# A change to a kernel

A Trainium2 kernel in Tile for eight cores. Each change is traced through the code before it is run; then its result is given, and at the end why.

## The inputs

From the reference program:

~~~python
kernel_name = 'mk_adj_resnorm_d2_adj_64_15752b'
def setup_float32(seed: int = 0):
    np.random.seed(seed)
    _w = jnp.asarray
    def _rec_inputs():
        import jax
        import jax.numpy as jnp
        _gk = jax.random.key(0)
        x = -0.0005207 + 1.001 * jax.random.normal(jax.random.fold_in(_gk, 1), (16, 1024, 64), jnp.float32)
        _w = (1.0 + jnp.arange(1024, dtype=jnp.float32)) ** -0.5
        _w = _w / _w.mean()
        _pij = jnp.clip(0.015625 * _w[:, None] * _w[None, :], 0.0, 1.0)
        _a = jax.random.uniform(jax.random.fold_in(_gk, 2), (1024, 1024)) < _pij
        _a = jnp.logical_or(_a, jnp.swapaxes(_a, -1, -2))
        _a = jnp.logical_or(_a, jnp.eye(1024, dtype=bool))
        _af = _a.astype(jnp.float32)
        _af = _af * jax.random.uniform(jax.random.fold_in(_gk, 3), (1024, 1024), jnp.float32, 0.05, 1)
        adj = _af
        return x, adj
    x, adj = _rec_inputs()
    def _L0_gnn_setup():
        import jax, jax.numpy as jnp
        import numpy as np
        B, N, C_IN, C_OUT = (16, 2048, 64, 64)
        key = jax.random.key(0)
        ks = jax.random.split(key, 7)
        scale = 1.0 / np.sqrt(C_IN)
        return {'x': jax.random.normal(ks[0], (B, N, C_IN), dtype=jnp.float32), 'adj': jax.random.uniform(ks[1], (N, N), dtype=jnp.float32), 'Wq': jax.random.normal(ks[2], (C_OUT, C_IN), dtype=jnp.float32) * scale, 'bq': jax.random.normal(ks[3], (C_OUT,), dtype=jnp.float32) * scale, 'Wk': jax.random.normal(ks[4], (C_OUT, C_IN), dtype=jnp.float32) * scale, 'bk': jax.random.normal(ks[5], (C_OUT,), dtype=jnp.float32) * scale, 'Wv': jax.random.normal(ks[6], (C_OUT, C_IN), dtype=jnp.float32) * scale}
    _L0_gnn_all = _L0_gnn_setup()
    _L0_gnn_in = {k: v for k, v in _L0_gnn_all.items() if k in ('Wq', 'bq', 'Wk', 'bk', 'Wv', )}
    del _L0_gnn_all
    def _L1_gnn_setup():
        import jax, jax.numpy as jnp
        import numpy as np
        B, N, IN_SIZE, K, OUT = (32, 2048, 64, 2, 64)
        NUM_MATRICES = 2 * K + 1
        key = jax.random.key(0)
        k1, k2, k3, k4 = jax.random.split(key, 4)
        inputs_and_state = jax.random.normal(k1, (B, N, IN_SIZE), dtype=jnp.float32)
        support0 = jax.random.uniform(k2, (N, N), dtype=jnp.float32) / N
        support1 = jax.random.uniform(k3, (N, N), dtype=jnp.float32) / N
        fan_in, fan_out = (IN_SIZE * NUM_MATRICES, OUT)
        std = 1.414 * np.sqrt(2.0 / (fan_in + fan_out))
        weight = jax.random.normal(k4, (fan_in, fan_out), dtype=jnp.float32) * std
        bias = jnp.zeros((OUT,), dtype=jnp.float32)
        return {'inputs_and_state': inputs_and_state, 'support0': support0, 'support1': support1, 'weight': weight, 'bias': bias}
    _L1_gnn_all = _L1_gnn_setup()
    _L1_gnn_in = {k: v for k, v in _L1_gnn_all.items() if k in ('weight', 'bias', )}
    del _L1_gnn_all
    return {
        "x": x,
        "adj": adj,
        "L0_gnn_Wq": _L0_gnn_in["Wq"],
        "L0_gnn_bq": _L0_gnn_in["bq"],
        "L0_gnn_Wk": _L0_gnn_in["Wk"],
        "L0_gnn_bk": _L0_gnn_in["bk"],
        "L0_gnn_Wv": _L0_gnn_in["Wv"],
        "L1_gnn_weight": _L1_gnn_in["weight"],
        "L1_gnn_bias": _L1_gnn_in["bias"],
    }
def setup_inputs():
    return {k: jnp.asarray(v).astype(jnp.bfloat16) for k, v in setup_float32(0).items()}
~~~

## The kernel

This version passes the check below.

~~~python
from concourse import mybir
import concourse.bass as bass
from concourse.masks import make_identity
F32 = mybir.dt.float32
BF = mybir.dt.bfloat16
ACT = mybir.ActivationFunctionType
ALU = mybir.AluOpType
AX = mybir.AxisListType
def input_shard_spec():
    return {"x": (("core_a", "core_b", "hbm"), None, None)}
def kernel(tc, ins, outs):
    nc = tc.nc
    E = mybir.EngineType
    with (
        tc.tile_pool(name="const", bufs=1) as cp,
        tc.tile_pool(name="data", bufs=1) as dp,
        tc.tile_pool(name="small", bufs=2) as sp,
        tc.tile_pool(name="psM", bufs=1, space=bass.MemoryType.PSUM) as psM,
    ):
        adjT = [dp.tile([128, 8, 4, 128], BF, name=f"adjT{half}") for half in range(2)]
        every = [dp.tile([128, 8, 512], BF, name=f"every{b}") for b in range(2)]
        with (
            tc.collective(replica_groups=[list(range(8))], shared_outs=[adjT[0][:], adjT[1][:], every[0][:], every[1][:]], sems=4) as cc,
            tc.manual_schedule(engines={E.PE, E.DVE, E.Activation}),
        ):
            body(tc, ins, outs, cc, cp, dp, sp, psM, adjT, every)
def body(tc, ins, outs, cc, cp, dp, sp, psM, adjT, every):
    nc = tc.nc
    x, adj = ins["x"], ins["adj"]
    wq, wk, bk, wv = (ins["L0_gnn_" + k] for k in ("Wq", "Wk", "bk", "Wv"))
    w1, b1 = ins["L1_gnn_weight"], ins["L1_gnn_bias"]
    out = outs[0]
    ident = cp.tile([128, 128], BF, name="ident")
    make_identity(nc, ident[:])
    x_sb = dp.tile([128, 2, 8, 64], BF, name="x_sb")
    wqk = cp.tile([64, 3, 64], BF, name="wqk")
    bk_sb = cp.tile([64, 1], BF, name="bk_sb")
    w1_sb = cp.tile([128, 5, 64], BF, name="w1_sb")
    bias_bc = cp.tile([128, 64], BF, name="bias_bc")
    adj_sb = dp.tile([128, 1024], BF, name="adj_sb")
    xv = x.rearrange("b (p t) c -> p b t c", t=8)
    nc.sync.dma_start(out=x_sb[:, 0], in_=xv[:, 0])
    nc.scalar.dma_start(out=wqk[:, 0, :], in_=wq[:, :])
    nc.scalar.dma_start(out=wqk[:, 1, :], in_=wk[:, :])
    nc.scalar.dma_start(out=bk_sb[:, 0:1], in_=bk[:].rearrange("(p f) -> p f", f=1))
    pid = nc.sync.partition_id()
    nc.sync.dma_start(out=adj_sb[:], in_=adj.rearrange("(p t) m -> p t m", t=8)[:, bass.ds(pid, 1), :].rearrange("p t m -> p (t m)"))
    nc.sync.dma_start(out=x_sb[:, 1], in_=xv[:, 1])
    nc.sync.dma_start(out=wqk[:, 2, :], in_=wv[:, :])
    nc.scalar.preload_act_table_set("natural_log_exp_and_others")
    w1v = w1.rearrange("(k c) o -> c k o", c=64)
    nc.gpsimd.dma_start(out=w1_sb[0:64], in_=w1v)
    nc.gpsimd.dma_start(out=w1_sb[64:128], in_=w1v)
    nc.gpsimd.dma_start(out=bias_bc[:], in_=b1[:].rearrange("(f c) -> f c", f=1).broadcast_to([128, 64]))
    cen = cp.tile([128, 128], BF, name="cen")
    nc.vector.memset(cen[:], 0.0)
    nc.vector.memset(cen[0:64, 0:64], -1.0 / 64)
    nc.vector.memset(cen[64:128, 64:128], -1.0 / 64)
    ones2 = cp.tile([128, 128], BF, name="ones2")
    nc.vector.memset(ones2[:], 0.0)
    nc.vector.memset(ones2[0:64, 0:64], 1.0 / 64)
    nc.vector.memset(ones2[64:128, 64:128], 1.0 / 64)
    onesblk = cp.tile([128, 2], BF, name="onesblk")
    nc.vector.memset(onesblk[:], 0.0)
    nc.vector.memset(onesblk[0:64, 0:1], 1.0 / 64)
    nc.vector.memset(onesblk[64:128, 1:2], 1.0 / 64)
    eps = cp.tile([128, 1], F32, name="eps")
    nc.vector.memset(eps[:], 1e-5)
    wvblk = cp.tile([128, 128], BF, name="wvblk")
    nc.vector.memset(wvblk[:], 0.0)
    w3blk = cp.tile([128, 3, 128], BF, name="w3blk")
    nc.vector.memset(w3blk[:], 0.0)
    nc.vector.tensor_add(cen[:], cen[:], ident[:])
    at = cp.tile([128, 128], BF, name="at")
    dvec = cp.tile([128, 1], F32, name="dvec")
    xt = [dp.tile([128, 512], BF, name=f"xt{b}") for b in range(2)]
    gt = [dp.tile([128, 1024], BF, name=f"gt{b}") for b in range(2)]
    v_sb = dp.tile([128, 8, 2, 64], BF, name="v_sb")
    negm = cp.tile([128, 16], F32, name="negm")
    ssum = cp.tile([128, 16], F32, name="ssum")
    rsum = cp.tile([128, 16], F32, name="rsum")
    Ex = dp.tile([128, 16, 1024], BF, name="Ex")
    us = dp.tile([128, 16, 64], BF, name="us")
    u_sb = dp.tile([128, 2, 8, 64], F32, name="u_sb")
    slot = dp.tile([128, 2, 512], BF, name="slot")
    P = {}
    def bank(tag, dtype=F32, shape=(128, 512)):
        return psM.tile(list(shape), dtype, name=tag)
    def transpose_x(b, pst):
        P["xt"] = pst
        for i in range(4):
            nc.tensor.transpose(pst[:, i, :], x_sb[:, b, 2 * i : 2 * i + 2, :].rearrange("p h c -> p (h c)"), ident[:])
    def xt_out(b):
        nc.vector.tensor_copy(xt[b][:], P["xt"][:].rearrange("a t p -> a (t p)"))
    def g_mm(b, h, psg):
        P["g", h] = psg
        nc.tensor.matmul(psg[:], lhsT=at[64 * h : 64 * h + 64, :], rhs=xt[b][64 * h : 64 * h + 64, :], start=True, stop=True)
    def g_out_act(b, h, lo, hi):
        nc.scalar.activation(gt[b][:, 512 * h + lo : 512 * h + hi], P["g", h][:, lo:hi], ACT.Identity, bias=dvec[:, 0:1])
    def g_out_dve(b, h, lo, hi):
        nc.vector.tensor_scalar(gt[b][:, 512 * h + lo : 512 * h + hi], P["g", h][:, lo:hi], dvec[:, 0:1], None, op0=ALU.add)
    def v_mm(b, tag):
        psv = P["v"] = bank(tag)
        for i in range(4):
            nc.tensor.matmul(psv[:, 128 * i : 128 * i + 128], lhsT=xt[b][:, 128 * i : 128 * i + 128], rhs=wvblk[:], start=True, stop=True, skip_group_check=True)
    def v_out(b):
        nc.scalar.copy(v_sb[:, :, b], P["v"][:].rearrange("p (t c) -> p t c", c=64))
    S = {}
    def s_mm(k):
        b, t = divmod(k, 8)
        S[k] = ps = psS.tile([128, 1024], F32, name="S")
        col = 512 * (t % 2) + 128 * (t // 2)
        for h in range(2):
            hs = slice(64 * h, 64 * h + 64)
            nc.tensor.matmul(ps[:, 512 * h : 512 * h + 512], lhsT=gt[b][hs, col : col + 128], rhs=xt[b][hs, :], start=True, stop=True)
    def s_max(k):
        nc.vector.tensor_reduce(negm[:, k : k + 1], S[k][:], axis=AX.X, op=ALU.max, negate=True)
    def s_exp(k):
        nc.scalar.activation(Ex[:, k, :], S[k][:], ACT.Exp, bias=negm[:, k : k + 1], accum_out=ssum[:, k : k + 1])
    with tc.tile_pool(name="ps0", bufs=1, space=bass.MemoryType.PSUM) as ps0:
        t0 = [ps0.tile([128, 4, 128], BF, name="b0"), *(ps0.tile([128, 512], F32, name=f"b{k}") for k in range(1, 6))]
        transpose_x(0, t0[0])
        xt_out(0)
        psw = t0[1]
        for h in range(2):
            hs = slice(64 * h, 64 * h + 64)
            nc.tensor.matmul(psw[hs, 0:128], lhsT=wqk[:, 1], rhs=wqk[:, 0].unsqueeze(1).broadcast_to([64, 2, 64]), start=True, stop=True, skip_group_check=True)
        nc.vector.tensor_copy(at[:], psw[:, 0:128])
        g_mm(0, 0, t0[4])
        g_mm(0, 1, t0[5])
        for h in range(2):
            hs = slice(64 * h, 64 * h + 64)
            nc.tensor.matmul(psw[hs, 192:193], lhsT=wqk[:, 0], rhs=bk_sb[:], start=True, stop=True, skip_group_check=True)
        nc.vector.tensor_copy(dvec[:], psw[:, 192:193])
        g_out_dve(0, 0, 0, 256)
        g_out_act(0, 1, 0, 256)
        g_out_dve(0, 0, 256, 512)
        for half in range(2):
            pt = bank(("mm", "acc")[half], BF, (128, 4, 128))
            for t in range(4):
                nc.tensor.transpose(pt[:, t, :], adj_sb[:, 4 * half + t :: 8], ident[:])
            nc.scalar.copy(slot[:, half], pt[:].rearrange("m t n -> m (t n)"))
            if half == 0:
                g_out_act(0, 1, 256, 512)
            inc = cc.remote_dma_broadcast_einops(adjT[half][:].rearrange("m r t n -> m r (t n)"), slot[:, half], remote_sem=cc.sems[half], repeat="R p f -> S p R f")
            cc.wait_inc(cc.sems[half], inc, acquire=[adjT[half][:]])
    psS_cm = tc.tile_pool(name="psS", bufs=3, space=bass.MemoryType.PSUM, reuse_waits="tile")
    psS = psS_cm.__enter__()
    s_mm(0)
    s_max(0)
    s_mm(1)
    s_exp(0)
    def wv_mm():
        psw2 = P["wv"] = bank("mm")
        for h in range(2):
            hs = slice(64 * h, 64 * h + 64)
            nc.tensor.matmul(psw2[hs, 0:64], lhsT=wqk[:, 2], rhs=cen[0:64, 0:64], start=True, stop=True, skip_group_check=True)
    def wv_out():
        for h in range(2):
            hs = slice(64 * h, 64 * h + 64)
            nc.scalar.copy(wvblk[hs, hs], P["wv"][hs, 0:64])
    wv_mm()
    wv_out()
    s_mm(2)
    w3 = cp.tile([128, 3, 64], F32, name="w3")
    w24 = cp.tile([128, 64], F32, name="w24")
    nc.gpsimd.tensor_add(w24[:], w1_sb[:, 2], w1_sb[:, 4])
    nc.gpsimd.tensor_add(w3[:, 0], w24[:], w24[:])
    nc.gpsimd.tensor_add(w3[:, 1], w1_sb[:, 1], w1_sb[:, 3])
    nc.gpsimd.tensor_sub(w3[:, 2], w1_sb[:, 0], w24[:])
    for h in range(2):
        hs = slice(64 * h, 64 * h + 64)
        nc.gpsimd.tensor_add(w3[hs, 2], w3[hs, 2], ident[hs, hs])
    w3m = cp.tile([128, 4], F32, name="w3m")
    bias_c = cp.tile([128, 64], BF, name="bias_c")
    def w3_means():
        nc.vector.tensor_reduce(w3m[:, 0:3], w3[:], axis=AX.X, op=ALU.add)
        nc.vector.tensor_reduce(w3m[:, 3:4], bias_bc[:], axis=AX.X, op=ALU.add)
        nc.vector.tensor_scalar_mul(w3m[:], w3m[:], 1.0 / 64)
        for k in range(3):
            for h in range(2):
                hs = slice(64 * h, 64 * h + 64)
                nc.gpsimd.tensor_scalar(w3blk[hs, k, hs], w3[hs, k], w3m[hs, k : k + 1], None, op0=ALU.subtract)
        nc.gpsimd.tensor_scalar(bias_c[:], bias_bc[:], w3m[:, 3:4], None, op0=ALU.subtract)
    ob = [dp.tile([128, 8, 64], BF, name=f"o{b}") for b in range(2)]
    biasb = bias_c[:].unsqueeze(1).broadcast_to([128, 8, 64])
    def w3_mm(dst, lhs, k, start):
        for i in range(4):
            nc.tensor.matmul(dst[:, 128 * i : 128 * i + 128], lhsT=lhs[:, 128 * i : 128 * i + 128], rhs=w3blk[:, k], start=start and i == 0, stop=False, skip_group_check=True)
    def a_blk(tn, tm):
        return adjT[tm // 4][:, tn, tm % 4, :]
    def u_mm(b, half, tag):
        if half == 0:
            P["u", b] = bank(tag)
        for tn in range(8):
            for tm in range(4 * half, 4 * half + 4):
                nc.tensor.matmul(P["u", b][:, 64 * tn : 64 * tn + 64], lhsT=a_blk(tn, tm), rhs=v_sb[:, tm, b], start=tn == 0 and tm == 0, stop=tm == 7, skip_group_check=True)
    def u_out(b):
        nc.scalar.copy(u_sb[:, b].rearrange("p t c -> p (t c)"), P["u", b][:])
    def recip(lo, hi):
        nc.vector.reciprocal(rsum[:, lo:hi], ssum[:, lo:hi])
    def us_pool(k):
        nc.gpsimd.tensor_scalar(us[:, k], u_sb[:, k // 8, k % 8], rsum[:, k : k + 1], None, op0=ALU.mult)
    def hop(dst, rhs, tms, tns, start):
        for k, tn in enumerate(tns):
            for tm in tms:
                nc.tensor.matmul(dst[:, 64 * k : 64 * k + 64], lhsT=a_blk(tn, tm), rhs=rhs[:, tm], start=start and k == 0 and tm == 0, stop=tm == 7, skip_group_check=True)
    def ln2(b, pv, lo, hi):
        n = hi - lo
        sq2 = sp.tile([128, n, 64], F32, name=f"sq2_{n}")
        ss = sp.tile([128, n], F32, name=f"ss_{n}")
        l2 = sp.tile([128, n], F32, name=f"l2_{n}")
        rs2 = sp.tile([128, n], F32, name=f"rs2_{n}")
        pv = pv.rearrange("p (t c) -> p t c", c=64)
        nc.scalar.activation(sq2[:], pv, ACT.Square)
        yield
        nc.vector.tensor_reduce(ss[:], sq2[:], axis=AX.X, op=ALU.add)
        nc.scalar.activation(l2[:], ss[:], ACT.Ln, bias=eps[:, 0:1], scale=1.0 / 64)
        nc.scalar.activation(rs2[:], l2[:], ACT.Exp, scale=-0.5)
        yield
        nc.vector.tensor_tensor(ob[b][:, lo:hi], pv, rs2[:].unsqueeze(2).broadcast_to([128, n, 64]), op=ALU.mult)
        send(b, lo, hi)
        yield
    ov = out.rearrange("(r b) (p t) c -> b p r (t c)", b=2, t=8)
    def send(b, lo, hi):
        if hi < 8:
            return
        inc = cc.remote_dma_broadcast_einops(every[b][:], ob[b][:].rearrange("p t c -> p (t c)"), remote_sem=cc.sems[2 + b], repeat="R p f -> S p R f")
        cc.wait_inc(cc.sems[2 + b], inc, acquire=[every[b][:]])
    sq0 = dp.tile([128, 512], BF, name="sq0")
    lv0 = dp.tile([128, 512], F32, name="lv0")
    rs0 = dp.tile([128, 512], F32, name="rs0")
    xn0 = dp.tile([128, 512], BF, name="xn0")
    z20 = dp.tile([128, 8, 64], BF, name="z20")
    a0 = dp.tile([128, 8, 64], BF, name="a0")
    z20f = z20[:].rearrange("p t c -> p (t c)")
    a0f = a0[:].rearrange("p t c -> p (t c)")
    def av0(lo, hi):
        if lo == 0:
            P["acc0"] = bank("mm")
            nc.tensor.matmul(P["acc0"][:], lhsT=cen[:], rhs=xt[0][:], start=True, stop=False, skip_group_check=True)
        for k in range(lo, hi):
            for h in range(2):
                nc.tensor.matmul(P["acc0"][64 * h : 64 * h + 64, :], lhsT=us[:, k], rhs=Ex[:, k, 512 * h : 512 * h + 512], start=False, stop=k == 7, skip_group_check=True)
    def var0_mm():
        P["var0"] = bank("acc")
        nc.tensor.matmul(P["var0"][:], lhsT=ones2[:], rhs=sq0[:], start=True, stop=True)
    def rstd0_act():
        nc.scalar.activation(lv0[:], P["var0"][:], ACT.Ln, bias=eps[:, 0:1])
        nc.scalar.activation(rs0[:], lv0[:], ACT.Exp, scale=-0.5)
    def z20_mm():
        P["z20"] = bank("mm")
        w3_mm(P["z20"], xn0, 0, True)
    def a0_mm(part):
        if part == 0:
            P["a0"] = bank("acc")
            w3_mm(P["a0"], xn0, 1, True)
        hop(P["a0"][:, 256 * part : 256 * part + 256], z20, range(8), range(4 * part, 4 * part + 4), False)
    def y0_mm(part):
        if part == 0:
            P["y0"] = bank("mm")
            nc.tensor.matmul(P["y0"][:], lhsT=ident[:], rhs=biasb, start=True, stop=False, skip_group_check=True)
            w3_mm(P["y0"], xn0, 2, False)
        hop(P["y0"][:, 256 * part : 256 * part + 256], a0, range(8), range(4 * part, 4 * part + 4), False)
    def nop():
        pass
    def us_pools(lo, hi):
        for k in range(lo, hi):
            us_pool(k)
    fill = [
        (lambda: (transpose_x(1, bank("acc", BF, (128, 4, 128))), v_mm(0, "mm")), lambda: v_out(0), lambda: xt_out(1)),
        (lambda: v_mm(1, "acc"), lambda: v_out(1), nop),
        (lambda: u_mm(0, 0, "mm"), nop, w3_means),
        (lambda: g_mm(1, 0, bank("acc")), nop, lambda: g_out_dve(1, 0, 0, 512)),
        (lambda: g_mm(1, 1, bank("acc")), lambda: g_out_act(1, 1, 0, 512), lambda: recip(0, 4)),
        (lambda: u_mm(0, 1, "mm"), lambda: u_out(0), lambda: us_pools(0, 4)),
        (lambda: u_mm(1, 0, "acc"), nop, lambda: (recip(4, 6), us_pools(4, 6))),
        (lambda: u_mm(1, 1, "acc"), lambda: u_out(1), lambda: (recip(6, 8), us_pools(6, 8))),
        (lambda: av0(0, 4), nop, nop),
        (lambda: av0(4, 8), lambda: nc.scalar.activation(sq0[:], P["acc0"][:], ACT.Square), nop),
        (var0_mm, rstd0_act, lambda: nc.vector.tensor_tensor(xn0[:], P["acc0"][:], rs0[:], op=ALU.mult)),
        (z20_mm, nop, lambda: (nc.vector.tensor_copy(z20f, P["z20"][:]), recip(8, 11), us_pools(8, 11))),
        (lambda: a0_mm(0), nop, nop),
        (lambda: a0_mm(1), lambda: nc.scalar.copy(a0f, P["a0"][:]), lambda: (recip(11, 13), us_pools(11, 13))),
        (lambda: y0_mm(0), nop, lambda: (recip(13, 14), us_pools(13, 14))),
        (nop, nop, nop),
    ]
    for k in range(16):
        pe, act, dve = fill[k]
        pe()
        act()
        if k + 3 < 16:
            s_mm(k + 3)
        if k + 1 < 16:
            s_max(k + 1)
        dve()
        if k + 1 < 16:
            s_exp(k + 1)
    psS_cm.__exit__(None, None, None)
    with tc.tile_pool(name="psT", bufs=1, space=bass.MemoryType.PSUM, reuse_waits="tile") as psT:
        T = [psT.tile([128, 512], F32, name=f"t{k}") for k in range(6)]
        acc1 = [T[2], T[3]]
        psv, pz2, pz1, pz0 = T[4], T[5], T[0], T[1]
        def av1(k):
            for q in range(2):
                for h in range(2):
                    nc.tensor.matmul(acc1[q][64 * h : 64 * h + 64, 0:256], lhsT=us[:, k], rhs=Ex[:, k, 512 * h + 256 * q : 512 * h + 256 * q + 256], start=False, stop=k == 15, skip_group_check=True)
        for q in range(2):
            nc.tensor.matmul(acc1[q][:, 0:256], lhsT=cen[:], rhs=xt[1][:, 256 * q : 256 * q + 256], start=True, stop=False, skip_group_check=True)
        for k in range(8, 14):
            av1(k)
        for k in (14, 15):
            recip(k, k + 1)
            nc.vector.tensor_scalar(us[:, k], u_sb[:, 1, k - 8], rsum[:, k : k + 1], None, op0=ALU.mult)
            av1(k)
        y0_mm(1)
        yc = dp.tile([128, 2, 256], BF, name="yc")
        sq = dp.tile([128, 2, 256], BF, name="sq")
        for q in range(2):
            nc.vector.tensor_copy(yc[:, 1 - q], acc1[1 - q][:, 0:256])
            nc.scalar.activation(sq[:, q], acc1[q][:, 0:256], ACT.Square)
        for i in range(4):
            nc.tensor.matmul(psv[:, 2 * i : 2 * i + 2], lhsT=sq[:, i // 2, 128 * (i % 2) : 128 * (i % 2) + 128], rhs=onesblk[:], start=True, stop=True, skip_group_check=True)
        ycf = yc[:].rearrange("p q n -> p (q n)")
        for k, pz in enumerate((pz2, pz1, pz0)):
            w3_mm(pz, ycf, k, True)
        lnv = dp.tile([128, 8], F32, name="lnv")
        rstd = dp.tile([128, 8], F32, name="rstd")
        nc.scalar.activation(lnv[:], psv[:, 0:8], ACT.Ln, bias=eps[:, 0:1])
        nc.scalar.activation(rstd[:], lnv[:], ACT.Exp, scale=-0.5)
        l0 = ln2(0, P["y0"][:], 0, 8)
        next(l0)
        z2 = dp.tile([128, 8, 64], BF, name="z2")
        z1 = dp.tile([128, 8, 64], F32, name="z1")
        z0 = dp.tile([128, 8, 64], BF, name="z0")
        def z_out(dst, src, lo, hi):
            nc.vector.tensor_tensor(dst[:, lo:hi], src[:].rearrange("p (t c) -> p t c", c=64)[:, lo:hi], rstd[:, lo:hi].unsqueeze(2).broadcast_to([128, hi - lo, 64]), op=ALU.mult)
        z_out(z2, pz2, 0, 4)
        z_out(z2, pz2, 4, 8)
        pa = [T[2], T[3]]
        lo4, hi4 = range(4), range(4, 8)
        hop(pa[0], z2, lo4, lo4, True)
        hop(pa[1], z2, lo4, hi4, True)
        z_out(z1, pz1, 0, 8)
        hop(pa[0], z2, hi4, lo4, False)
        next(l0)
        a1 = dp.tile([128, 8, 64], BF, name="a1")
        def a1_out(g):
            nc.vector.tensor_tensor(a1[:, 4 * g : 4 * g + 4], pa[g][:, 0:256].rearrange("p (t c) -> p t c", c=64), z1[:, 4 * g : 4 * g + 4], op=ALU.add)
        a1_out(0)
        z_out(z0, pz0, 0, 8)
        hop(pa[1], z2, hi4, hi4, False)
        a1_out(1)
        next(l0)
        py = [T[4], T[5]]
        for g in range(2):
            nc.tensor.matmul(py[g][:, 0:256], lhsT=ident[:], rhs=bias_c[:].unsqueeze(1).broadcast_to([128, 4, 64]), start=True, stop=False, skip_group_check=True)
            hop(py[g], a1, lo4, (lo4, hi4)[g], False)
        l1 = [ln2(1, py[g][:, 0:256], 4 * g, 4 * g + 4) for g in range(2)]
        for g in range(2):
            nc.tensor.matmul(py[g][:, 0:256], lhsT=ident[:], rhs=z0[:, 4 * g : 4 * g + 4], start=False, stop=False, skip_group_check=True)
            hop(py[g], a1, hi4, (lo4, hi4)[g], False)
            for _ in l1[g]:
                pass
    for b in range(2):
        nc.sync.dma_start(out=ov[b][:, 0:4], in_=every[b][:, 0:4])
        (nc.gpsimd if b == 0 else nc.scalar).dma_start(out=ov[b][:, 4:8], in_=every[b][:, 4:8])
~~~

## The check

Each version is built for the chip and then run in the instruction-level simulator with its race detector on. The run must end, and the outputs must be finite and agree with the reference within bounds. A version can fail by a data race, a semaphore race, a deadlock, NaN or inf, wrong values, a read of memory that it has not written, or a refusal by the build. The simulator fills memory that was never written with NaN and refuses most reads of bytes that still belong to an earlier tile. Tile gives a tile its slot at its first write; tiles of one tag take their slots in the order in which the code first writes them, while other ready work may be reordered; a deadlock over slots is found when the kernel is built.

## Change 1, to the kernel above

~~~diff
--- before.py
+++ after.py
@@ -21,7 +21,7 @@
         every = [dp.tile([128, 8, 512], BF, name=f"every{b}") for b in range(2)]
         with (
             tc.collective(replica_groups=[list(range(8))], shared_outs=[adjT[0][:], adjT[1][:], every[0][:], every[1][:]], sems=4) as cc,
-            tc.manual_schedule(engines={E.PE, E.DVE, E.Activation}),
+            tc.manual_schedule(engines={E.PE, E.DVE, E.Activation, E.Pool}),
         ):
             body(tc, ins, outs, cc, cp, dp, sp, psM, adjT, every)
 def body(tc, ins, outs, cc, cp, dp, sp, psM, adjT, every):
@@ -135,7 +135,7 @@
         g_out_dve(0, 0, 0, 256)
         g_out_act(0, 1, 0, 256)
         g_out_dve(0, 0, 256, 512)
-        for half in range(2):
+        def adj_block(half):
             pt = bank(("mm", "acc")[half], BF, (128, 4, 128))
             for t in range(4):
                 nc.tensor.transpose(pt[:, t, :], adj_sb[:, 4 * half + t :: 8], ident[:])
@@ -144,23 +144,22 @@
                 g_out_act(0, 1, 256, 512)
             inc = cc.remote_dma_broadcast_einops(adjT[half][:].rearrange("m r t n -> m r (t n)"), slot[:, half], remote_sem=cc.sems[half], repeat="R p f -> S p R f")
             cc.wait_inc(cc.sems[half], inc, acquire=[adjT[half][:]])
+        adj_block(0)
+        for h in range(2):
+            hs = slice(64 * h, 64 * h + 64)
+            nc.tensor.matmul(psw[hs, 128:192], lhsT=wqk[:, 2], rhs=cen[0:64, 0:64], start=True, stop=True, skip_group_check=True)
+        for h in range(2):
+            hs = slice(64 * h, 64 * h + 64)
+            nc.scalar.copy(wvblk[hs, hs], psw[hs, 128:192])
     psS_cm = tc.tile_pool(name="psS", bufs=3, space=bass.MemoryType.PSUM, reuse_waits="tile")
     psS = psS_cm.__enter__()
     s_mm(0)
     s_max(0)
+    adj_block(1)
     s_mm(1)
     s_exp(0)
-    def wv_mm():
-        psw2 = P["wv"] = bank("mm")
-        for h in range(2):
-            hs = slice(64 * h, 64 * h + 64)
-            nc.tensor.matmul(psw2[hs, 0:64], lhsT=wqk[:, 2], rhs=cen[0:64, 0:64], start=True, stop=True, skip_group_check=True)
-    def wv_out():
-        for h in range(2):
-            hs = slice(64 * h, 64 * h + 64)
-            nc.scalar.copy(wvblk[hs, hs], P["wv"][hs, 0:64])
-    wv_mm()
-    wv_out()
+    v_mm(0, "mm")
+    v_out(0)
     s_mm(2)
     w3 = cp.tile([128, 3, 64], F32, name="w3")
     w24 = cp.tile([128, 64], F32, name="w24")
@@ -189,10 +188,10 @@
             nc.tensor.matmul(dst[:, 128 * i : 128 * i + 128], lhsT=lhs[:, 128 * i : 128 * i + 128], rhs=w3blk[:, k], start=start and i == 0, stop=False, skip_group_check=True)
     def a_blk(tn, tm):
         return adjT[tm // 4][:, tn, tm % 4, :]
-    def u_mm(b, half, tag):
-        if half == 0:
+    def u_mm(b, half, tag, part=None):
+        if half == 0 and part != 1:
             P["u", b] = bank(tag)
-        for tn in range(8):
+        for tn in range(8) if part is None else range(4 * part, 4 * part + 4):
             for tm in range(4 * half, 4 * half + 4):
                 nc.tensor.matmul(P["u", b][:, 64 * tn : 64 * tn + 64], lhsT=a_blk(tn, tm), rhs=v_sb[:, tm, b], start=tn == 0 and tm == 0, stop=tm == 7, skip_group_check=True)
     def u_out(b):
@@ -256,39 +255,40 @@
             P["a0"] = bank("acc")
             w3_mm(P["a0"], xn0, 1, True)
         hop(P["a0"][:, 256 * part : 256 * part + 256], z20, range(8), range(4 * part, 4 * part + 4), False)
-    def y0_mm(part):
+    def y0_mm(part, tns=None):
         if part == 0:
             P["y0"] = bank("mm")
             nc.tensor.matmul(P["y0"][:], lhsT=ident[:], rhs=biasb, start=True, stop=False, skip_group_check=True)
             w3_mm(P["y0"], xn0, 2, False)
-        hop(P["y0"][:, 256 * part : 256 * part + 256], a0, range(8), range(4 * part, 4 * part + 4), False)
+        for tn in tns or range(4):
+            tn += 4 * part
+            hop(P["y0"][:, 64 * tn : 64 * tn + 64], a0, range(8), [tn], False)
     def nop():
         pass
     def us_pools(lo, hi):
         for k in range(lo, hi):
             us_pool(k)
     fill = [
-        (lambda: (transpose_x(1, bank("acc", BF, (128, 4, 128))), v_mm(0, "mm")), lambda: v_out(0), lambda: xt_out(1)),
-        (lambda: v_mm(1, "acc"), lambda: v_out(1), nop),
-        (lambda: u_mm(0, 0, "mm"), nop, w3_means),
-        (lambda: g_mm(1, 0, bank("acc")), nop, lambda: g_out_dve(1, 0, 0, 512)),
-        (lambda: g_mm(1, 1, bank("acc")), lambda: g_out_act(1, 1, 0, 512), lambda: recip(0, 4)),
+        (lambda: transpose_x(1, bank("acc", BF, (128, 4, 128))), nop, lambda: xt_out(1)),
+        (lambda: (g_mm(1, 0, bank("mm")), v_mm(1, "acc")), lambda: v_out(1), lambda: g_out_dve(1, 0, 0, 512)),
+        (lambda: u_mm(0, 0, "mm", 0), nop, nop),
+        (lambda: (g_mm(1, 1, bank("acc")), u_mm(0, 0, "mm", 1)), lambda: g_out_act(1, 1, 0, 512), w3_means),
+        (lambda: u_mm(1, 0, "acc"), nop, lambda: recip(0, 4)),
         (lambda: u_mm(0, 1, "mm"), lambda: u_out(0), lambda: us_pools(0, 4)),
-        (lambda: u_mm(1, 0, "acc"), nop, lambda: (recip(4, 6), us_pools(4, 6))),
-        (lambda: u_mm(1, 1, "acc"), lambda: u_out(1), lambda: (recip(6, 8), us_pools(6, 8))),
-        (lambda: av0(0, 4), nop, nop),
+        (lambda: u_mm(1, 1, "acc"), lambda: u_out(1), lambda: (recip(4, 6), us_pools(4, 6))),
+        (lambda: av0(0, 4), nop, lambda: (recip(6, 8), us_pools(6, 8))),
         (lambda: av0(4, 8), lambda: nc.scalar.activation(sq0[:], P["acc0"][:], ACT.Square), nop),
-        (var0_mm, rstd0_act, lambda: nc.vector.tensor_tensor(xn0[:], P["acc0"][:], rs0[:], op=ALU.mult)),
-        (z20_mm, nop, lambda: (nc.vector.tensor_copy(z20f, P["z20"][:]), recip(8, 11), us_pools(8, 11))),
-        (lambda: a0_mm(0), nop, nop),
-        (lambda: a0_mm(1), lambda: nc.scalar.copy(a0f, P["a0"][:]), lambda: (recip(11, 13), us_pools(11, 13))),
-        (lambda: y0_mm(0), nop, lambda: (recip(13, 14), us_pools(13, 14))),
+        (var0_mm, rstd0_act, nop),
+        (nop, nop, lambda: nc.vector.tensor_tensor(xn0[:], P["acc0"][:], rs0[:], op=ALU.mult)),
+        (z20_mm, nop, lambda: (nc.vector.tensor_copy(z20f, P["z20"][:]), recip(8, 10), us_pools(8, 10))),
+        (lambda: a0_mm(0), nop, lambda: (recip(10, 12), us_pools(10, 12))),
+        (lambda: a0_mm(1), lambda: nc.scalar.copy(a0f, P["a0"][:]), nop),
+        (lambda: y0_mm(0), nop, lambda: (recip(12, 14), us_pools(12, 14))),
         (nop, nop, nop),
     ]
     for k in range(16):
         pe, act, dve = fill[k]
         pe()
-        act()
         if k + 3 < 16:
             s_mm(k + 3)
         if k + 1 < 16:
@@ -296,6 +296,7 @@
         dve()
         if k + 1 < 16:
             s_exp(k + 1)
+        act()
     psS_cm.__exit__(None, None, None)
     with tc.tile_pool(name="psT", bufs=1, space=bass.MemoryType.PSUM, reuse_waits="tile") as psT:
         T = [psT.tile([128, 512], F32, name=f"t{k}") for k in range(6)]
@@ -313,7 +314,7 @@
             recip(k, k + 1)
             nc.vector.tensor_scalar(us[:, k], u_sb[:, 1, k - 8], rsum[:, k : k + 1], None, op0=ALU.mult)
             av1(k)
-        y0_mm(1)
+        y0_mm(1, range(0, 2))
         yc = dp.tile([128, 2, 256], BF, name="yc")
         sq = dp.tile([128, 2, 256], BF, name="sq")
         for q in range(2):
@@ -324,6 +325,7 @@
         ycf = yc[:].rearrange("p q n -> p (q n)")
         for k, pz in enumerate((pz2, pz1, pz0)):
             w3_mm(pz, ycf, k, True)
+        y0_mm(1, range(2, 4))
         lnv = dp.tile([128, 8], F32, name="lnv")
         rstd = dp.tile([128, 8], F32, name="rstd")
         nc.scalar.activation(lnv[:], psv[:, 0:8], ACT.Ln, bias=eps[:, 0:1])
@@ -348,9 +350,9 @@
         def a1_out(g):
             nc.vector.tensor_tensor(a1[:, 4 * g : 4 * g + 4], pa[g][:, 0:256].rearrange("p (t c) -> p t c", c=64), z1[:, 4 * g : 4 * g + 4], op=ALU.add)
         a1_out(0)
-        z_out(z0, pz0, 0, 8)
         hop(pa[1], z2, hi4, hi4, False)
         a1_out(1)
+        z_out(z0, pz0, 0, 8)
         next(l0)
         py = [T[4], T[5]]
         for g in range(2):
@@ -360,8 +362,10 @@
         for g in range(2):
             nc.tensor.matmul(py[g][:, 0:256], lhsT=ident[:], rhs=z0[:, 4 * g : 4 * g + 4], start=False, stop=False, skip_group_check=True)
             hop(py[g], a1, hi4, (lo4, hi4)[g], False)
-            for _ in l1[g]:
-                pass
+            next(l1[g])
+        for _ in range(2):
+            for g in range(2):
+                next(l1[g])
     for b in range(2):
         nc.sync.dma_start(out=ov[b][:, 0:4], in_=every[b][:, 0:4])
         (nc.gpsimd if b == 0 else nc.scalar).dma_start(out=ov[b][:, 4:8], in_=every[b][:, 4:8])
~~~

### Trace

1. The hunks in order.
   - `manual_schedule` gains `E.Pool`.
   - The `adj_block` loop becomes a function: block 0 stays in `ps0`, and block 1 is issued after `s_max(0)`.
   - The `wv` product moves from tag "mm" to `psw[hs, 128:192]`. `v_mm(0, "mm")` and `v_out(0)` replace `wv_mm`/`wv_out`.
   - `u_mm` gains `part`, and `y0_mm` gains `tns`.
   - The `fill` rows are rearranged over tags "mm" and "acc".
   - In the 16-trip loop `act()` moves from before `s_mm` to after `s_exp`.
   - `y0_mm(1)` is split around the `w3_mm` calls.
   - `z_out(z0, ...)` moves below `a1_out(1)`.
   - The `l1` generators are interleaved.

2. `E.Pool` in the schedule list keeps Pool instructions in the order written. The Pool work includes the identity, the weight DMAs, the `w24`/`w3` adds, the `w3blk` subtracts, `us_pools`, and the last output DMA. Does any of it sit before its producer in the text? The `w3` adds follow the `w1_sb` loads, and `w3_means` (trip 3) reads `w3m` after the vector writes on the lines above. `us_pools` needs the loop order and is taken up in step 7.

3. `psw` columns: 0:128 hold `at`, 192:193 hold `dvec`, and 128:192 are new. `psw` is a [128, 512] F32 tile, so 64 more columns fit. The operands `wqk[:, 2]` and `cen[0:64, 0:64]` are written earlier by DMA and by the vector `tensor_add`. `start=True` clears written-bits over the bank on those quadrants, which the Trainium skill's PSUM page says touches bits and not data, and no group there accumulates later. The copies into `wvblk[hs, hs]` come after the memset of `wvblk`. Nothing is broken here.

4. Does `adj_block(1)` outside `ps0` use a closed pool? Its bank is `bank("acc")` from `psM`, and `t0` is touched only through `g_out_act` when `half == 0`. The `adjT[1]` broadcast keeps `cc.sems[1]` and its `wait_inc`, whose acquire precedes the first reader, `u_mm(0, 1, ...)` at trip 5. That closes.

5. Tag rotation, one slot each.
   - "mm": adj 0, v(0), g(1,0) at trip 1, u0 at 2, acc0 at 7, z20 at 11, y0 at 14.
   - "acc": adj 1, transposed x at 0, v(1) at 1, g(1,1) at 3, u1 at 4, var0 at 9, a0 at 12.
   - Is each tile's last reader issued before the next first write? v(0) is read before the loop, and g(1,0) is read in trip 1's `dve`. v(1) is read by trip 1's `act`, g(1,1) by trip 3's `act`, and u0 by trip 5's `act`, before acc0 in trip 7.
   - u1 is read by trip 6's `act`, before var0. acc0 is last read by trip 10's `dve`, before z20 at 11. var0 is read at 9, before a0 at 12. z20 is read at 11, before y0.
   - `P["v"]` is reassigned at trip 1 after `v_out(0)`. No slot cycle is found.

6. The `ssum` reads, given that trip k ends with `s_exp(k+1)`: `recip(0, 4)` at trip 4 has exps 0..4. `recip(4, 6)` at 6 has exps to 6, and `recip(6, 8)` at 7 has exps to 7. `recip(8, 10)` at 11, `recip(10, 12)` at 12 (exps to 12) and `recip(12, 14)` at 14 (exps to 14) are covered too. All have writers above them.

7. Now the moved `act()`. The trip reads `pe()`, `s_mm`, `s_max`, `dve()`, `s_exp`, `act()`. For each row, does the `dve` entry consume what the same row's `act` produces?
   - Trip 1: `v_out(1)` against `g_out_dve(1, 0, ...)`: no link.
   - Trip 3: `g_out_act(1, 1, ...)` against `w3_means`: no link. `gt[1]` is first read by `s_mm(8)` in trip 5, after both halves.
   - Trip 5: `(lambda: u_mm(0, 1, "mm"), lambda: u_out(0), lambda: us_pools(0, 4))`. Here `dve` is `us_pools(0, 4)`, and it now runs before `u_out(0)`.
   - Trip 6: `u_out(1)` against `us_pools(4, 6)`, which reads batch 0 only: no link.
   - Trips 8, 9, 10: `sq0` is used at 9; `rstd0_act` now ends trip 9 and `xn0` stays in trip 10, which accommodates it. Trip 13's `a0f` copy is read at 14.

8. Follow trip 5. `us_pool(k)` for k = 0..3 is `nc.gpsimd.tensor_scalar(us[:, k], u_sb[:, k // 8, k % 8], rsum[:, k : k + 1], ...)`, so it reads `u_sb[:, 0, 0..3]`. The only writer of `u_sb[:, 0]` is `u_out(0)`: `nc.scalar.copy(u_sb[:, b]..., P["u", b][:])`. Is there an earlier call? `u_out(0)` appears once, in this row, and `u_out(1)` follows in trip 6. No memset covers `u_sb`. At the first `us_pool(0)`, no byte of `u_sb` has a writer in program order.

9. Could tracking put the copy first anyway? Dependencies come from the traced order, in which the read precedes the write, so the only edge is write-after-read: the copy waits for the Pool read. Pool being in manual order also keeps the read where it stands. The tile gets its slot at its first write, so this read even precedes that. In the earlier version `act()` preceded `dve()`, and the same row was sound.

10. Consequence: `us[:, 0..3]` would be formed from unwritten `u_sb`, NaN by the simulator's fill, and `av0(0, 4)` would carry it into `acc0`. The unwritten read itself comes first. `us_pools(4, 6)` and later ones follow `u_out(0)` and are fine.

11. The tail. `y0_mm(1, range(0, 2))` and `range(2, 4)` cover tn 4..7 once, all before `ln2(0, P["y0"]...)` is advanced. `z0` is written before the `py` matmuls read it. `T[4]`/`T[5]` are reused after `psv`/`pz2` are read. Each `l1` generator is advanced three times, ends at its third yield, and only g = 1 sends, after g = 0's multiply into `ob[1]`. The `sp` tags have two slots for the two live 4-wide sets. These hold.

12. One fault is certain on every schedule: trip 5 reads `u_sb[:, 0]` before its only write. The forecast is a read of never-written memory, met ahead of any NaN in an output.

Verdict before the run: it reads memory that it has not written, or goes out of bounds (chance of passing: 3 in 100).

### Result

The version read memory that it had not written, or went out of bounds.

~~~text
concourse.bass_interp.WorkerFailure: Worker process crashed during simulation: 1 (exit code 1), 2 (exit code 1), 3 (exit code 1), 4 (exit code 1), 5 (exit code 1), 6 (exit code 1), 7 (exit code 1), 8 (exit code 1)
Worker 1 raised RuntimeError: Attempt to read data for sbuf tensor u_sb_170 (id: 35) accessed memory that's uninitialized
(The other workers' errors are in this exception's `raised`, and on stderr.)
~~~

## Trying a fix

Step 8 found it: worker 1's "u_sb_170 (id: 35)" is the `u_sb` that trip 5's `us_pools(0, 4)` reads before `u_out(0)`. The Pool reads must follow that copy and precede `av0(0, 4)`; trip 6's `dve` does both and keeps the moved `act()`.

~~~diff
--- before.py
+++ after.py
@@ -275,6 +275,6 @@
         (lambda: (g_mm(1, 1, bank("acc")), u_mm(0, 0, "mm", 1)), lambda: g_out_act(1, 1, 0, 512), w3_means),
         (lambda: u_mm(1, 0, "acc"), nop, lambda: recip(0, 4)),
-        (lambda: u_mm(0, 1, "mm"), lambda: u_out(0), lambda: us_pools(0, 4)),
-        (lambda: u_mm(1, 1, "acc"), lambda: u_out(1), lambda: (recip(4, 6), us_pools(4, 6))),
+        (lambda: u_mm(0, 1, "mm"), lambda: u_out(0), nop),
+        (lambda: u_mm(1, 1, "acc"), lambda: u_out(1), lambda: (recip(4, 6), us_pools(0, 6))),
         (lambda: av0(0, 4), nop, lambda: (recip(6, 8), us_pools(6, 8))),
         (lambda: av0(4, 8), lambda: nc.scalar.activation(sq0[:], P["acc0"][:], ACT.Square), nop),
~~~

Trip 5 ends with `u_out(0)`, trip 6 forms `us[:, 0..5]`, and trip 7 reads only 0..3. `recip(0, 4)` and `recip(4, 6)` precede the Pool work. No tile or bank is added. `u_sb[:, 1]` is written in trip 6 and first read in trip 11. The remaining risk is a fault that the early stop hid in the bank rotation, the Pool order or the rearranged tail; recounting the tags shows none. Chance of passing: 90 in 100.

The patched version passed the check.

The pass confirms that ordering trip 5's copy before the reads cured the fault; it was not run on a chip. It adds no wait beyond the true dependency, and the moved `act()` stays. Six Pool products now stand in trip 6's entry. Pool's own order is unchanged, since no other Pool work lies between the two places; what changes is that the four products are now traced after the copy. Calling `u_out(0)` before `us_pools(0, 4)` in trip 5's `dve` entry is another place, with that copy then ahead of `s_exp(6)`.

## Why change 1 failed

A read traced before its write gets no data from it: dependencies follow traced order, so the pair has only a write-after-read edge. The code gives the order, and the message names the tensor that was read unwritten. In the passing kernel `act()` ran before `dve()`, which made the same row sound. A chip would multiply stale SBUF bytes into `us[:, 0..3]` and so give wrong values (not run).

The trace in hindsight. Steps 7 and 8 decided it, and both hold. Step 9's doubt, whether tracking might put the copy first anyway, is settled by the failing result. The counts of step 6 hold on a recount, and the patched version keeps them. Its premise is loose: a trip now ends with `act()`, not with `s_exp(k+1)`, which changes no count. Step 2's list is loose: Pool's one output DMA is that of `ov[0][:, 4:8]` while the last one is on `nc.scalar`, and it leaves out work such as the `bias_c` subtract. Step 10's NaN reaching `acc0` was not observed, since the run stopped at the read.

To carry over. When a software-pipelined loop's per-trip call order is changed, go through every row of its table together with the loop's own calls. Check that no call now placed ahead of another reads what that other must write first, or overwrites what that other must still read.
